# A change to a kernel

A Trainium2 kernel in Tile. Each change is traced through the code before it is run; then its result is given, and at the end why.

## The inputs

From the reference program:

~~~python
kernel_name = 'mk_xattn_seq_d4_seqx_r4_3a6ed1'
~~~

The reference program's inputs, by name, type and shape:

~~~text
x: float32 [4, 1024, 288]
ctx_1152: float32 [4, 64, 288]
mask_BxSxS2_ff0: float32 [4, 1024, 64]
L0_xattn_ln1_g: float32 [288]
L0_xattn_ln1_b: float32 [288]
L0_xattn_wq1: float32 [288, 288]
L0_xattn_bq1: float32 [288]
L0_xattn_wk1: float32 [288, 288]
L0_xattn_bk1: float32 [288]
L0_xattn_wv1: float32 [288, 288]
L0_xattn_bv1: float32 [288]
L0_xattn_wo1: float32 [288, 288]
L0_xattn_bo1: float32 [288]
L0_xattn_ln2_g: float32 [288]
L0_xattn_ln2_b: float32 [288]
L0_xattn_wq2: float32 [288, 288]
L0_xattn_bq2: float32 [288]
L0_xattn_wk2: float32 [288, 288]
L0_xattn_bk2: float32 [288]
L0_xattn_wv2: float32 [288, 288]
L0_xattn_bv2: float32 [288]
L0_xattn_wo2: float32 [288, 288]
L0_xattn_bo2: float32 [288]
L0_xattn_ln3_g: float32 [288]
L0_xattn_ln3_b: float32 [288]
L0_xattn_wfc1: float32 [1152, 288]
L0_xattn_bfc1: float32 [1152]
L0_xattn_wfc2: float32 [288, 1152]
L0_xattn_bfc2: float32 [288]
L1_xattn_Wq: float32 [288, 288]
L1_xattn_Wk: float32 [288, 288]
L1_xattn_Wv: float32 [288, 288]
L1_xattn_Wo: float32 [288, 288]
L1_xattn_Wk_vip: float32 [288, 288]
L1_xattn_Wv_vip: float32 [288, 288]
L1_xattn_Wo_vip: float32 [288, 288]
L2_xattn_ln1_g: float32 [288]
L2_xattn_ln1_b: float32 [288]
L2_xattn_Wq1: float32 [288, 288]
L2_xattn_Wk1: float32 [288, 288]
L2_xattn_Wv1: float32 [288, 288]
L2_xattn_Wo1: float32 [288, 288]
L2_xattn_bo1: float32 [288]
L2_xattn_ln2_g: float32 [288]
L2_xattn_ln2_b: float32 [288]
L2_xattn_Wq2: float32 [288, 288]
L2_xattn_Wk2: float32 [288, 288]
L2_xattn_Wv2: float32 [288, 288]
L2_xattn_Wo2: float32 [288, 288]
L2_xattn_bo2: float32 [288]
L2_xattn_ln3_g: float32 [288]
L2_xattn_ln3_b: float32 [288]
L2_xattn_Wff1: float32 [288, 2304]
L2_xattn_bff1: float32 [2304]
L2_xattn_Wff2: float32 [1152, 288]
L2_xattn_bff2: float32 [288]
L3_xattn_ln1_g: float32 [288]
L3_xattn_ln1_b: float32 [288]
L3_xattn_wq1: float32 [288, 288]
L3_xattn_bq1: float32 [288]
L3_xattn_wk1: float32 [288, 288]
L3_xattn_bk1: float32 [288]
L3_xattn_wv1: float32 [288, 288]
L3_xattn_bv1: float32 [288]
L3_xattn_wo1: float32 [288, 288]
L3_xattn_bo1: float32 [288]
L3_xattn_ln2_g: float32 [288]
L3_xattn_ln2_b: float32 [288]
L3_xattn_wq2: float32 [288, 288]
L3_xattn_bq2: float32 [288]
L3_xattn_wk2: float32 [288, 288]
L3_xattn_bk2: float32 [288]
L3_xattn_wv2: float32 [288, 288]
L3_xattn_bv2: float32 [288]
L3_xattn_wo2: float32 [288, 288]
L3_xattn_bo2: float32 [288]
L3_xattn_ln3_g: float32 [288]
L3_xattn_ln3_b: float32 [288]
L3_xattn_wfc1: float32 [1152, 288]
L3_xattn_bfc1: float32 [1152]
L3_xattn_wfc2: float32 [288, 1152]
L3_xattn_bfc2: float32 [288]
~~~

## The kernel

This version passes the check below. Parts that the changes do not touch are left out, as marked.

~~~python
import math
from contextlib import ExitStack, contextmanager
import concourse.bass as bass
import concourse.tile as tile
from concourse import mybir, bass_isa
from concourse.masks import make_identity
from concourse._compat import with_exitstack
F32 = mybir.dt.float32
BF16 = mybir.dt.bfloat16
I32 = mybir.dt.int32
AF = mybir.ActivationFunctionType
ALU = mybir.AluOpType
AX = mybir.AxisListType
PSUM = bass.MemoryType.PSUM
P = 128
B, S, C, H, D, T, FF = 4, 1024, 288, 16, 18, 64, 1152
NTB = S // P
NT = B * NTB
CK, NC3 = 96, 3
HP = 32
NG = 4
N_VIP = T - 4
MAGIC = 12582912.0
SCALE = 1.0 / math.sqrt(D)
N_TERMS = 6
EXP, GELU = "exp", "gelu"
CB = (C + N_TERMS) // NC3
class Net:
# ... lines 29 to 32 left out
        self.wk = None
# ... lines 34 to 49 left out
    def work(self, name, bufs=2):
        outer = self.wk
        with self.tc.tile_pool(name=name, bufs=bufs) as self.wk:
            yield
        self.wk = outer
    def ps2(self):
        return self.pa.tile([P, 2, 512], F32, tag="A", name="ps2")
    def ps1(self, dt=F32):
        return self.pb.tile([P, 512 if dt == F32 else 1024], dt, tag="B", name="ps1")
    def tmp(self, n, tag, dt=F32):
        return self.wk.tile([P, n], dt, tag=tag, name=tag)
# ... lines 61 to 72 left out
        st = self.stat([P, NTB, 6], "st")
# ... lines 74 to 81 left out
        nc.scalar.activation(y, y, AF.Exp, scale=-0.5)
# ... lines 83 to 115 left out
        kc = n // width
        am = self.stat([P, 1], "am")
        nc.vector.tensor_reduce(am, h, AX.X, ALU.max, apply_absolute_value=True)
        sc = self.stat([P, 1], "sc")
# ... lines 120 to 126 left out
        qT = self.wk.tile([width, kc, P], BF16, tag=f"qT{n}", name="qT")
# ... lines 128 to 143 left out
            "T": pool.tile([width, n_in // width, n_out + 1], BF16, name=f"{name}T"),
# ... lines 145 to 150 left out
    def quant_weight(self, pool, w, wd, bias, col0=0):
# ... lines 152 to 154 left out
        width, kc, _ = w["T"].shape
# ... lines 156 to 175 left out
            q = self.wk.tile([CK, n_in], BF16, tag=f"wq{n_in}", name="wq")
# ... lines 177 to 191 left out
        for vec, key in ((zw, "zw"), (nsw, "nsw")):
# ... lines 193 to 210 left out
        kc = lhs.shape[1]
# ... lines 212 to 228 left out
        ps = self.ps1()
# ... lines 230 to 233 left out
    def row_tile(self, ap, i):
        return ap[i * HP : (i + 1) * HP]
    def scores_qk(self, qT, kT, g, qt, i):
        ps = self.ps2()
# ... lines 238 to 248 left out
        for pr in range(2):
# ... lines 250 to 278 left out
        ps = self.ps1()
# ... lines 280 to 284 left out
    def pad_tile(self, pool, name, one=False):
# ... lines 286 to 301 left out
    def ctx_keys_T(self, kbd, pairs, bias=None):
# ... lines 303 to 331 left out
        ps = self.ps2()
# ... lines 333 to 374 left out
    def quant_self(self, L, w):
        tc, nc = self.tc, self.nc
        with tc.tile_pool(name=f"{L}aw", bufs=1) as wp, tc.tile_pool(name=f"{L}at", bufs=1) as at:
# ... lines 378 to 381 left out
            with tc.tile_pool(name=f"{L}an", bufs=2) as np_, self.work(f"{L}anw"):
# ... lines 383 to 385 left out
            with tc.tile_pool(name=f"{L}ep", bufs=3) as ep, self.work(f"{L}ak"):
# ... lines 387 to 394 left out
    def quant_ctx(self, L, w, ctxT, mask):
        tc, nc = self.tc, self.nc
        with ExitStack() as es:
            wp = es.enter_context(tc.tile_pool(name=f"{L}cw", bufs=1))
            ct = es.enter_context(tc.tile_pool(name=f"{L}ct", bufs=1))
# ... lines 400 to 408 left out
            kbd = ct.tile([P, B, NG, 4 * T], F32, name="kbd")
            vbd = ct.tile([P, B, 8, 2 * D], F32, name="vbd")
            nc.gpsimd.memset(vbd, 0.0)
            with tc.tile_pool(name=f"{L}cn", bufs=2) as np_, self.work(f"{L}cnw"):
# ... lines 413 to 470 left out
    def quant_ff(self, L, w, out):
        tc, nc = self.tc, self.nc
        x = self.x
        with ExitStack() as es:
# ... lines 475 to 479 left out
            with tc.tile_pool(name=f"{L}fn", bufs=1) as np_, self.work(f"{L}fnw"):
# ... lines 481 to 573 left out
    def vip_block(self, w, ctxT):
        tc, nc = self.tc, self.nc
        x = self.x
        with (
            tc.tile_pool(name="vw", bufs=1) as wp,
            tc.tile_pool(name="vt", bufs=2) as vt,
            self.work("vk"),
        ):
            wq = self.load_w(wp, w["Wq"], NG * P, "wq")
# ... lines 583 to 587 left out
            kbd = wp.tile([P, B, NG, 4 * T], F32, name="kbd")
            vbd = [wp.tile([P, B, 8, 2 * D], F32, name=f"vbd{n}") for n in range(2)]
            parts = (slice(0, N_VIP), slice(N_VIP, T))
            with tc.tile_pool(name="vn", bufs=1) as np_:
# ... lines 592 to 615 left out
            for b in range(B):
                for hf in range(2):
                    t0 = b * NTB + hf * 4
                    xT = vt.tile([CK, NC3, 512], F32, tag="xT", name="xT")
                    for j in range(4):
                        self.transpose_f32(xT[:, :, j * P : (j + 1) * P], x[:, t0 + j, :], CK, NC3)
                    qT = vt.tile([P, NG, 512], F32, tag="qT", name="qT")
# ... lines 623 to 692 left out
        nc.vector.tensor_reduce(nmn, src, AX.X, ALU.min, negate=True)
# ... lines 694 to 713 left out
        nc.scalar.activation(z, z, AF.Exp, scale=-1.0)
# ... lines 715 to 721 left out
        ps = self.ps1()
# ... lines 723 to 730 left out
    def fq_self_attn(self, w):
        tc, nc = self.tc, self.nc
        with ExitStack() as es:
# ... lines 734 to 741 left out
            with tc.tile_pool(name="f1w", bufs=1) as wp, tc.tile_pool(name="f1n", bufs=2) as np_:
# ... lines 743 to 763 left out
            sums = gp.tile([P, NT, H], F32, name="sums")
            at, ld, ep = pool("f1a", 1), pool("f1l", 2), pool("f1e", 3)
# ... lines 766 to 771 left out
                qT = at.tile([P, NG, S], F32, tag="qT", name="qT")
# ... lines 773 to 851 left out
    def fq_ctx_attn(self, w, ctxT):
        tc, nc = self.tc, self.nc
        with ExitStack() as es:
# ... lines 855 to 862 left out
            kbd = gp.tile([P, B, NG, 4 * T], F32, name="kbd")
# ... lines 864 to 866 left out
            with tc.tile_pool(name="f2n", bufs=1) as np_:
# ... lines 868 to 900 left out
            with tc.tile_pool(name="f2w", bufs=1) as wp:
                g2 = self.load_bc(wp, w["ln2_g"], C, "g2")
                b2 = self.load_bc(wp, w["ln2_b"], C, "b2")
                wq = self.load_w(wp, w["Wq2"], C, "wq")
# ... lines 905 to 919 left out
            sums = gp.tile([P, NT, H], F32, name="sums")
# ... lines 921 to 945 left out
            for t in range(NT):
# ... lines 947 to 952 left out
                nc.scalar.activation(e, ps, AF.Exp)
                pb = self.wk.tile([P, H, T], BF16, tag="exb", name="exb")
                nc.vector.tensor_scalar(pb, e, MAGIC, MAGIC, ALU.add, ALU.subtract)
                ssum = self.stat([P, H], "ssum")
                nc.vector.tensor_reduce(ssum, pb, AX.X, ALU.add)
                nc.vector.tensor_scalar(ssum, ssum, kq["zp"][:, 1:2], None, ALU.mult)
                eT = self.probs_T(pb.rearrange("p h k -> p (h k)"))
# ... lines 960 to 967 left out
    def fq_ff(self, w):
# ... lines 969 to 971 left out
        with (
            tc.tile_pool(name="f3w", bufs=1) as wp,
            tc.tile_pool(name="f3t", bufs=2) as ft,
            self.work("f3k"),
        ):
# ... lines 977 to 983 left out
            for b in range(B):
                stats = self.ln_stats(b, 1e-5)
                for hf in range(2):
                    hT = ft.tile([CK, NC3, 512], F32, tag="hT", name="hT")
                    for j in range(4):
                        h = self.ln_apply(b, hf * 4 + j, stats, g3, b3)
                        self.transpose_f32(hT[:, :, j * P : (j + 1) * P], h, CK, NC3)
                    u = ft.tile([P, nf, 512], F32, tag="u", name="u")
                    for f in range(nf):
# ... lines 993 to 1003 left out
                        nc.scalar.activation(
                            gl, ps[:, 0, :], AF.Gelu, bias=bf1[:, nf + f : nf + f + 1]
# ... lines 1006 to 1009 left out
                    for j in range(4):
                        t = b * NTB + hf * 4 + j
# ... lines 1012 to 1017 left out
        self.tc, self.nc, self.wk = net.tc, net.nc, None
        for k in ("cp", "sm", "idf", "idb", "ones", "x"):
            setattr(self, k, getattr(net, k))
class Fast(Net):
    R_MIN, R_MAX = 1e-30, 1e25
    def __init__(self, ctx, tc):
# ... lines 1024 to 1028 left out
        self.tiny = self.cp.tile([P, 1], F32, name="tiny")
        self.nc.vector.memset(self.tiny, 1e-8)
        self.nc.vector.memset(self.bad, 0.0)
    def verdict(self):
        nc = self.nc
        s = self.cp.tile([P, 1], F32, name="bads")
        nc.vector.tensor_reduce(s, self.bad, AX.X, ALU.max)
# ... lines 1036 to 1041 left out
    def psum8(self, name):
        with self.tc.tile_pool(name=f"{name}p", bufs=8, space=PSUM) as self.pb:
            yield
    def watch_range(self, lo, hi, t, name):
        nc = self.nc
        p = t.shape[0]
        ext = self.sm.tile([p, 2], F32, tag="ext", name=name)
        nc.vector.tensor_reduce(ext[:, 0:1], t, AX.X, ALU.max)
        nc.vector.tensor_reduce(ext[:, 1:2], t, AX.X, ALU.min)
        nc.vector.tensor_scalar(ext[:, 0:1], ext[:, 0:1], hi, None, ALU.is_gt)
        nc.vector.tensor_scalar(ext[:, 1:2], ext[:, 1:2], lo, None, ALU.is_lt)
        n = self.n_bad
        self.n_bad += 1
        nc.vector.tensor_tensor(self.bad[:p, n : n + 1], ext[:, 0:1], ext[:, 1:2], ALU.max)
    @staticmethod
    def weave(gens, width, every):
        gens, active, rounds = list(gens), [], 0
        while gens or active:
            if gens and len(active) < width and (rounds % every == 0 or not active):
                active.append(gens.pop(0))
            rounds += 1
            for g in list(active):
# ... lines 1064 to 1109 stand in the diff
        kc = (n + terms) // width
        if am is None:
# ... lines 1112 to 1118 stand in the diff
        for j in range(m):
            t = h[:, j, :]
            nc.vector.tensor_scalar(t, t, rs[:, j : j + 1], MAGIC, ALU.mult, ALU.add)
# ... lines 1122 to 1129 stand in the diff
        per, most = (2, kc) if kc == NC3 else (1, 5)
        for j0 in range(0, m, per):
            for c0 in range(0, kc, most):
                r = min(most, kc - c0)
                ps = self.ps1(BF16)
                for j in range(per):
                    for c in range(r):
                        k = j * r + c
                        nc.tensor.transpose(
                            ps[:width, k * P : (k + 1) * P],
                            q[:, j0 + j, (c0 + c) * width : (c0 + c + 1) * width],
                            self.idb,
                        )
                nc.scalar.copy(
                    qT[:, c0 : c0 + r, j0 * P : (j0 + per) * P].rearrange(
                        "p c (a t) -> p a c t", a=per
# ... lines 1146 to 1152 stand in the diff
    def norm_stats_of(self, t0, m, eps):
        nc = self.nc
        st = self.stat([P, NTB, 6], "st")[:, :m]
        mv = self.stat([P, NTB, 2], "mv")[:, :m]
        for j in range(m):
            nc.vector.bn_stats(st[:, j, :], self.x[:, t0 + j, :])
            nc.vector.bn_aggr(mv[:, j, :], st[:, j, :])
# ... lines 1160 to 1176 left out
    def norm_apply(self, h, t, stats, g, beta, t0=None):
        nc = self.nc
        rstd, nmr = stats
        j = t % NTB if t0 is None else t - t0
        nc.scalar.activation(
            h, self.x[:, t, :], AF.Identity, bias=nmr[:, j : j + 1], scale=rstd[:, j : j + 1]
# ... lines 1183 to 1185 left out
    def round_levels(self, h, tag):
        nc = self.nc
        _, m, n = h.shape
        sc = self.sm.tile([P, m], F32, tag=f"sc{tag}", name="sc", bufs=10)
        nc.vector.tensor_reduce(sc, h, AX.X, ALU.max, apply_absolute_value=True)
# ... lines 1191 to 1199 left out
    def turn_levels(self, q, width, qT):
        nc = self.nc
        _, m, n = q.shape
        kc = n // width
        ps = self.ps1(BF16)
        for j in range(m):
            for c in range(kc):
                k = j * kc + c
# ... lines 1208 to 1210 left out
        nc.scalar.copy(
            qT.rearrange("p c (a t) -> p a c t", a=m),
            ps[:width, : m * kc * P].rearrange("p (a c t) -> p a c t", a=m, c=kc),
        )
    def level_weight(self, pool, np_, parts, n_in, width, name, p=CK, spread=True):
        nc = self.nc
        n_out = sum(wd.shape[0] for wd, _ in parts)
        kc = n_in // width
        w = {"T": pool.tile([width, kc, n_out], BF16, name=f"{name}T")}
# ... lines 1220 to 1223 left out
        for wd, bias in parts:
            no = wd.shape[0]
            oc = no // p
            if spread:
                nc.gpsimd.dma_start(w["b"][:, col0 : col0 + no], bias.partition_broadcast(P))
# ... lines 1229 to 1232 left out
            nc.vector.tensor_reduce(mx, wn, AX.X, ALU.max)
            nc.vector.tensor_reduce(mn, wn, AX.X, ALU.min)
# ... lines 1235 to 1249 left out
            for c in range(oc):
# ... lines 1251 to 1253 left out
                q = self.wk.tile([p, n_in], BF16, tag=f"wq{n_in}", name="wq")
                nc.vector.tensor_scalar(q, t, hi[:, c : c + 1], None, ALU.min)
                for k0 in range(0, kc, 8):
                    m = min(8, kc - k0)
# ... lines 1258 to 1291 left out
    def level_pieces(self, np_, wd, n_in, width, p, put, sw, bias=None):
# ... lines 1293 to 1295 left out
        kc = (n_in + extra) // width
        per = max(1, 1152 // n_in)
# ... lines 1298 to 1303 left out
        for c0 in range(0, oc, per):
# ... lines 1305 to 1310 left out
            st = self.sm.tile([P, 6, 4], F32, tag="wps", name="wps", bufs=2)
# ... lines 1312 to 1332 left out
            for n in range(len(runs) + 1):
                now = ahead
# ... lines 1335 to 1375 left out
    def ctx_aside(self, w, ctxT, mask, cw, np_):
# ... lines 1377 to 1391 left out
        wq, wo = cw["wq"], cw["wo"]
# ... lines 1393 to 1475 left out
    def self_aside(self, w, sw, np_):
        nc = self.nc
        st = np_.tile([P, 2 * NG + 2 * NC3], F32, name="ssw")
        at = 0
# ... lines 1480 to 1495 left out
        ps = self.ps1()
# ... lines 1497 to 1504 left out
    def psum_attn(self, name):
        with (
            self.tc.tile_pool(name=f"{name}s", bufs=3, space=PSUM) as self.pa,
            self.tc.tile_pool(name=f"{name}b", bufs=2, space=PSUM) as self.pb,
        ):
            yield
    def quant_self(self, L, w, beside, ready):
        tc, nc = self.tc, self.nc
        with ExitStack() as es:
            pool = lambda name, bufs: es.enter_context(tc.tile_pool(name=name, bufs=bufs))
            wp, at = pool(f"{L}aw", 1), pool(f"{L}at", 2)
# ... lines 1516 to 1520 left out
                    m = {"T": wp.tile([CK, NC3, NG * P], BF16, name=f"w{k}1T")}
# ... lines 1522 to 1543 left out
            ep = pool(f"{L}ep", 6)
            es.enter_context(self.work(f"{L}ak"))
            ext = wp.tile([P, 2, 2 * B * NG], F32, name="sext")
# ... lines 1547 to 1574 left out
            def values(b):
                st = state[b]
# ... lines 1577 to 1593 left out
            def operands(b, g):
                st = state[b]
# ... lines 1596 to 1619 left out
            def output(b):
                a = state[b]["a"]
                now = None
                for j in range(0, NTB + 2, 2):
# ... lines 1624 to 1637 left out
                    now = ahead
# ... lines 1639 to 1661 left out
            state = {}
# ... lines 1663 to 1674 left out
            late, done = [], []
            def weigh(b, g, qh, kt, es_):
                st = state[b]
# ... lines 1678 to 1689 left out
                if done and kt == 1:
                    turn_heads()
                if kt == NTB - 1:
                    o = self.tmp(512, "oT")
                    nc.vector.tensor_copy(o, acc)
                    done.append((b, g, qh, o))
            def turn_heads():
                b, g, qh, o = done.pop()
                heads_done(b, g, qh, o)
                if (g, qh) == (NG - 1, 1):
                    side.append(output(b))
# ... lines 1701 to 1703 left out
            for b in range(B):
                state[b]["a"] = at.tile([P, NTB, C], F32, tag="a", name="a")
                for g in range(NG):
                    if g + 1 < NG:
                        side.insert(0, operands(b, g + 1))
                    elif b + 1 < B:
                        while side:
                            step()
                        side.append(operands(b + 1, 0))
                    if g == 1 and b + 1 < B:
                        side.append(levels(b + 1))
                        side.append(values(b + 1))
                    qT, kT = state[b]["qk", g]
                    for qh in range(2):
                        for kt in range(NTB):
                            pss = [self.ps2() for _ in range(2)]
                            for i in range(4):
                                nc.tensor.matmul(
                                    pss[i // 2][:, i % 2, :],
                                    lhsT=self.row_tile(kT, i)[:, kt * P : (kt + 1) * P],
                                    rhs=self.row_tile(qT, i)[:, qh * 512 : (qh + 1) * 512],
# ... lines 1725 to 1728 left out
                            for ps in pss:
                                e = ep.tile([P, 2, 512], F32, tag="e", name="e")
                                nc.scalar.activation(e, ps, AF.Exp, scale=SCALE)
                                es_.append(e)
                            late.append((b, g, qh, kt, es_))
                            if len(late) > 1:
                                weigh(*late.pop(0))
                            step()
            while late:
                weigh(*late.pop(0))
            turn_heads()
            run(spare)
            while side:
                step()
            self.watch_range(self.R_MIN, self.R_MAX, ext.rearrange("p a n -> p (a n)"), "wt")
    def stored_weight(self, pool, T_, sw, bias, name):
        nc = self.nc
        n = T_.shape[2]
        w = {"T": pool.tile(list(T_.shape), BF16, name=f"{name}T")}
        nc.sync.dma_start(w["T"], T_)
        for k, v in (("sw", sw), ("b", bias)):
            if v is None:
                continue
# ... lines 1752 to 1754 left out
    def quant_net(self, L, w, ctxT, mask, out, ready=None, vip=None):
        tc, nc = self.tc, self.nc
        with ExitStack() as es:
            pool = lambda name, bufs=1, **k: es.enter_context(
                tc.tile_pool(name=name, bufs=bufs, **k)
            )
            wp, dr = pool(f"{L}cv"), pool(f"{L}cd", space=bass.MemoryType.DRAM)
            cw = {
                "wq": {
                    "T": wp.tile([CK, NC3, NG * P], BF16, name="wq2T"),
# ... lines 1765 to 1769 left out
                "kbd": dr.tile([P, B, NG, 2 * T], F32, name="kbdd"),
# ... lines 1771 to 1781 left out
            self.quant_self(L, w, beside, ready)
# ... lines 1783 to 1791 left out
            first = next(ctx)
# ... lines 1793 to 1797 left out
            tops = fp.tile([P, NT], F32, name="tops")
            ctx_gens = [first] + [next(ctx) for _ in range(2 * B - 1)]
            cw["ext"] = rext
            ff_gens = self.ff_stage(g3, b3, w1, w2, tops, out, nb + 1)
            stages = [
                (ctx_gens, nb, lambda i, d: True, None),
                (ff_gens, nb + 1, lambda i, d: i // 2 in d[0], None),
            ]
            if vip:
# ... lines 1807 to 1816 stand in the diff
                es.enter_context(self.work(f"{L}rk"))
                parts = self.key_parts(vp)
                prep, vk = ExitStack(), []
                pk = prep.enter_context(tc.tile_pool(name="vn", bufs=1))
# ... lines 1821 to 1838 stand in the diff
            else:
                self.pb = pool(f"{L}p", 8, space=PSUM)
                es.enter_context(self.work(f"{L}rk"))
            self.run_stages(stages)
            for n, (t, what) in enumerate(
                ((rext, "wt"),) + (((ext, "vwx"),) if vip else ())
# ... lines 1845 to 1849 left out
    def ctx_stage(self, cw, g2, b2, pool, nb):
        nc = self.nc
        wq, wo, kb = cw["wq"], cw["wo"], cw["kb"]
        keys = {}
        def fetch(b):
            kbd = pool.tile([P, NG, 2 * T], F32, tag="kbd", name="kbd")
            vbd = pool.tile([P, 8, 2, HP], F32, tag="vbd", name="vbd")
            nc.sync.dma_start(kbd, cw["kbd"][:, b])
            nc.sync.dma_start(vbd, cw["vbd"][:, b])
            keys[b] = kbd, vbd
        def tokens(b, hf):
            t0 = b * NTB + hf * 4
            if hf == 0:
# ... lines 1863 to 1883 stand in the diff
                g = n
                if g < NG:
                    ps = self.ps1()
                    for k in range(NC3):
                        nc.tensor.matmul(
                            ps,
                            lhsT=wq["T"][:, k, g * P : (g + 1) * P],
                            rhs=hT[:, k, :],
                            start=(k == 0),
                            stop=(k == NC3 - 1),
# ... lines 1894 to 1903 stand in the diff
                        ps = self.ps1()
                        nc.tensor.matmul(
                            ps, lhsT=kbd[rows, g, :], rhs=qs[g][rows, :], start=True, stop=True
                        )
# ... lines 1908 to 1914 stand in the diff
                    for pr in range(2):
                        nc.tensor.matmul(
                            ps[pr * 64 : (pr + 1) * 64, :],
                            lhsT=vbd[:, 2 * g + pr].rearrange("p r d -> p (r d)"),
                            rhs=es_[g][:, pr, :],
                            start=True,
                            stop=True,
# ... lines 1922 to 1928 stand in the diff
                    for j in range(4):
                        cols = slice(j * P, (j + 1) * P)
                        nc.tensor.transpose(ps[:, cols], os_[g][:, cols], self.idf)
                    o = ps.rearrange("p (t i d) -> p t i d", t=4, i=4)
# ... lines 1933 to 1938 left out
                        ALU.mult,
                    )
                    m = (2 * b + hf) * NG + g
                    rf = r.rearrange("p t i o -> p (t i o)")
# ... lines 1943 to 1954 stand in the diff
    def ff_stage(self, g3, b3, w1, w2, tops, out, nb):
        nc = self.nc
        x = self.x
        stats = {}
# ... lines 1959 to 1974 stand in the diff
            for j in range(2):
                for n in range(3):
                    cols = slice(n * 384, (n + 1) * 384)
                    ps = self.ps1()
                    self.mm(ps[:, :384], hT[:, :, j * P : (j + 1) * P], w1["T"], n * 384, (n + 1) * 384)
                    nc.vector.tensor_tensor_reduce(
                        out=ff[:, j, cols],
                        in0=ps[:, :384],
                        in1=w1["sw"][:, cols],
                        scale=1.0,
                        scalar=-3e38,
                        op0=ALU.mult,
# ... lines 1987 to 2008 stand in the diff
        for j in range(sc.shape[1]):
            cols.append(self.tmp(P, "scol"))
            self.nc.vector.tensor_scalar(cols[j], self.ones, sc[:, j : j + 1], None, ALU.mult)
        return cols
    def over_tokens(self, sc, srep=None, cols=None):
        nc = self.nc
        m = sc.shape[1]
        ps = self.ps1()
# ... lines 2017 to 2021 left out
        if srep is None:
# ... lines 2023 to 2025 left out
    def pair_keys(self, kbd, pairs, bias=None):
        nc = self.nc
        for g in range(NG):
# ... lines 2029 to 2039 left out
            for i in range(4):
                rows = slice(i * HP, (i + 1) * HP)
                c0 = i % 2 * T
                dst = kbd[rows, :, g, c0 : c0 + T]
                src = ps[rows, : B * T].rearrange("p (b k) -> p b k", b=B)
                if bias is None:
                    nc.vector.tensor_copy(dst, src)
                else:
                    nc.vector.tensor_scalar(dst, src, bias[rows, g : g + 1], None, ALU.add)
    def prob_shift(self, gp, tp, top, sums, step):
# ... lines 2050 to 2053 left out
        r = tp.tile([P, NT * H], F32, name="rs")
# ... lines 2055 to 2062 left out
        parts = gp.tile([P, 3, NT * H], BF16, name="parts")
        for k in range(3):
            nc.vector.tensor_copy(parts[:, k, :], u)
            if k < 2:
                nc.vector.tensor_tensor(u, u, parts[:, k, :], ALU.subtract)
        return pd, parts
    def add_shift(self, qT, sp, parts, t):
        nc = self.nc
        for k in range(3):
            nc.gpsimd.tensor_copy(
                sp[:, :, D + k : D + k + 1], parts[:, k, t * H : (t + 1) * H].unsqueeze(2)
            )
        ps = self.ps1(BF16)
# ... lines 2076 to 2087 left out
        ps = self.ps1()
# ... lines 2089 to 2101 left out
    def product4(self, outs, lhs, rhs):
# ... lines 2103 to 2108 left out
        for i, o in enumerate(outs):
            nc.tensor.matmul(
                o,
                lhsT=self.row_tile(lhs(i), i)[:, 2, :],
                rhs=self.row_tile(rhs(i), i)[:, 2, :],
# ... lines 2114 to 2116 left out
    def key_parts(self, pool):
        nc = self.nc
        one = pool.tile([P, 4], F32, name="kp1")
# ... lines 2120 to 2133 left out
        sel = pool.tile([P, 2, P], F32, name="kps")
        nc.vector.memset(ind, 0.0)
        nc.vector.memset(flat, 0.0)
        for k in range(2):
# ... lines 2138 to 2143 left out
            nc.scalar.copy(sel[:, k, :], ps[:, :P])
        return ind.rearrange("p a k d s -> p a (k d s)"), sel
    def vip_aside(self, w, ctxT, vd, np_):
        nc = self.nc
        own = []
        for n, keys in enumerate((slice(0, N_VIP), slice(N_VIP, T))):
# ... lines 2150 to 2154 left out
            own.append(c)
# ... lines 2156 to 2160 left out
        def spread(dst, pairs):
# ... lines 2162 to 2172 left out
            for i in range(4):
                rows = slice(i * HP, (i + 1) * HP)
# ... lines 2175 to 2178 left out
        for g in range(NG):
            wk = [columns(n, g, f"wk{n}") for n in ("Wk", "Wk_vip")]
            wv = [columns(n, g, f"wv{n}") for n in ("Wvp", "Wv_vipp")]
            wos = []
            for n in ("Wop", "Wo_vipp"):
                wos.append(np_.tile([P, C], F32, tag=n, name=n))
                nc.sync.dma_start(wos[-1], w[n][g * P : (g + 1) * P, :])
# ... lines 2186 to 2199 stand in the diff
                for n in range(2):
                    for pr in range(2):
                        rows = slice(pr * 64, (pr + 1) * 64)
                        nc.tensor.matmul(
                            pss[pr][:, :C],
                            lhsT=ts[1 + n][rows, b, :],
                            rhs=wos[n][rows, :],
                            start=(n == 0),
                            stop=(n == 1),
                        )
# ... lines 2210 to 2251 stand in the diff
                    ps[c * 32 : (c + 1) * 32, :],
                    lhsT=ind[:, k, :],
                    rhs=e[:, 4 * k + c, :],
                    start=(k == 0),
                    stop=(k == 1),
# ... lines 2257 to 2281 stand in the diff
                    ps[:, :C],
                    lhsT=e[:, m, j * P : (j + 1) * P],
                    rhs=vo[:, m, :],
# ... lines 2285 to 2294 stand in the diff
        with ExitStack() as es:
            pool = lambda name, bufs, **k: es.enter_context(tc.tile_pool(name=name, bufs=bufs, **k))
            gp, dr = pool("f1g", 1), pool("f1d", 1, space=bass.MemoryType.DRAM)
            raw = [dr.tile([P, NTB, 3 * C], F32, name=f"raw{b}") for b in range(B)]
            rawq = [dr.tile([P, NTB, C], F32, name=f"rawq{b}") for b in range(B)]
            kept = {
                "kbd4": [P, B, NG, 4 * T], "kbd": [P, B, NG, 2 * T], "vbd": [P, B, 8, 2, HP]
            }
            keep = {k: dr.tile(n, BF16, name=f"d{k}") for k, n in kept.items()}
            mx = gp.tile([P, NT, 3], F32, name="mx")
            nmn = gp.tile([P, NT, 3], F32, name="nmn")
            qmx = gp.tile([P, NT, 1], F32, name="qmx")
            qmn = gp.tile([P, NT, 1], F32, name="qmn")
            kq = {}
            side = []
            def aside(n=1):
                while side and n:
                    if next(side[0], side) is side:
# ... lines 2313 to 2315 left out
            def context(np_):
                t = {k: np_.tile(n, BF16, name=k) for k, n in kept.items()}
                kbd4, kbd, vbd = (t[k] for k in kept)
# ... lines 2319 to 2363 left out
                for i in range(4):
                    rows = slice(i * HP, (i + 1) * HP)
# ... lines 2366 to 2368 left out
                    nc.gpsimd.tensor_copy(kbd[rows, :, :, c0 : c0 + T], src)
                    yield
                for b in range(B):
# ... lines 2372 to 2374 left out
                    for r in range(2):
                        rows = slice(r * T, (r + 1) * T)
# ... lines 2377 to 2383 left out
            with (
                self.psum("f1p"),
                tc.tile_pool(name="f1w", bufs=1) as wp,
                tc.tile_pool(name="f1n", bufs=2) as np_,
                self.work("f1k"),
            ):
# ... lines 2390 to 2393 left out
                side.append(context(wp))
# ... lines 2395 to 2419 left out
    def fq_passes(self, w, q, step, raw, rawq, qmx, qmn, side, aside):
        tc, nc = self.tc, self.nc
        with ExitStack() as es:
# ... lines 2423 to 2431 left out
            tp = tops.enter_context(tc.tile_pool(name="f1m", bufs=1))
            top = tp.tile([P, NT, H], F32, name="top")
            sums = tp.tile([P, NT, H], F32, name="sums")
            with (
                tc.tile_pool(name="f1l", bufs=3) as ld,
                tc.tile_pool(name="f1a", bufs=1) as at,
                tc.tile_pool(name="f1e", bufs=4) as ep,
                tc.tile_pool(name="f1x", bufs=3, space=PSUM) as self.pa,
                tc.tile_pool(name="f1y", bufs=2, space=PSUM) as self.pb,
            ):
# ... lines 2442 to 2473 left out
                for b in range(B):
                    ahead = levels(b + 1) if b + 1 < B else None
                    for g in range(NG):
                        for qt in range(NTB):
# ... lines 2478 to 2484 left out
                            for pr in range(2):
# ... lines 2486 to 2488 left out
                                for j, sc in enumerate(scs):
                                    nc.scalar.activation(
# ... lines 2491 to 2493 left out
                                        scale=rstep,
# ... lines 2495 to 2499 left out
            with tops:
                pd, parts = self.prob_shift(gp, tp, top, sums, step)
# ... lines 2502 to 2505 left out
            at, ot, ep = pool("f1o", 1), pool("f1q", 2), pool("f1p", 2)
# ... lines 2507 to 2592 left out
            late = []
# ... lines 2594 to 2610 left out
    def fq_tail(self, w, kq, keep, rawq, mx, nmn, beside):
        tc, nc = self.tc, self.nc
        with ExitStack() as es:
# ... lines 2614 to 2617 left out
            kt = {k: gp.tile(keep[k][1], BF16, name=k) for k in ("kbd", "vbd")}
            qb = [dr.tile([P, NG, S], BF16, name=f"qb{b}") for b in range(B)]
            with (
                self.psum8("f2"),
                tc.tile_pool(name="f2q", bufs=1) as qp,
                self.work("f2k0", 3),
            ):
# ... lines 2625 to 2628 left out
                sums = qp.tile([P, NT, H], F32, name="sums")
# ... lines 2630 to 2642 left out
                for t in range(NT):
# ... lines 2644 to 2659 left out
                    for m in range(2):
# ... lines 2661 to 2669 left out
                        nc.scalar.activation(
# ... lines 2671 to 2673 left out
                            scale=rstep,
# ... lines 2675 to 2681 left out
                pd, parts = self.prob_shift(gp, qp, top, sums, step)
# ... lines 2683 to 2700 left out
            def probs(t0):
                b, j0 = divmod(t0, NTB)
# ... lines 2703 to 2743 left out
            def forward(t0):
# ... lines 2745 to 2758 left out
                for f0 in range(0, nf, 2):
                    fs = range(f0, min(f0 + 2, nf))
                    cols = [c for f in fs for c in (nf + f, f)]
                    pss = [self.pf.tile([P, 512], F32, tag="F", name="psf") for _ in cols]
# ... lines 2763 to 2795 left out
            for t0 in range(0, NT, 4):
                gens = [probs(t0)] + ([forward(before), some(8)] if before is not None else [])
# ... lines 2798 to 2806 left out
    def scores_pair(self, qT, kT, g, qt, pr):
        pss = [self.ps2() for _ in range(2)]
# ... lines 2809 to 2819 left out
    def attend_levels(self, ep, qT, keys, v, b, qh, oT, step, late, aside):
# ... lines 2821 to 2837 left out
        for g in range(NG):
            kz = keys(g)
            for kt in range(NTB):
                pss = [self.ps2() for _ in range(2)]
# ... lines 2842 to 2857 left out
                if len(late) > 2:
                    st = late.pop(0)
# ... lines 2860 to 2862 left out
def tile_blocks(ctx: ExitStack, tc: tile.TileContext, a: dict, out: bass.AP):
# ... lines 2864 to 2873 left out
    with tc.tile_pool(name="L3sd", bufs=1, space=bass.MemoryType.DRAM) as dr:
        ready = {k: dr.tile([CK, NC3, NG * P], BF16, name=f"d{k}") for k in "qk"}
        ready |= {k: dr.tile([CK, NC3, C], BF16, name=f"d{k}") for k in "vo"}
        ready |= {f"s{k}": dr.tile([P, NG], F32, name=f"ds{k}") for k in "qk"}
        ready |= {f"s{k}": dr.tile([C], F32, name=f"ds{k}") for k in "vo"}
# ... lines 2879 to 2881 left out
    with tc.If(again > 0):
        gen = General(net)
# ... lines 2884 to 2948 left out
~~~

## The check

Each version is built for the chip and then run in the instruction-level simulator with its race detector on. The run must end, and the outputs must be finite and agree with the reference within bounds. A version can fail by a data race, a semaphore race, a deadlock, NaN or inf, wrong values, a read of memory that it has not written, or a refusal by the build. The simulator fills memory that was never written with NaN and refuses most reads of bytes that still belong to an earlier tile. Tile gives a tile its slot at its first write; tiles of one tag take their slots in the order in which the code first writes them, while other ready work may be reordered; a deadlock over slots is found when the kernel is built.

## Change 1, to the kernel above

~~~diff
--- before.py
+++ after.py
@@ -1064,46 +1064,48 @@
                 if next(g, gens) is gens:
                     active.remove(g)
     def run_stages(self, stages):
-        state = [{"gens": list(st[0]), "next": 0, "busy": 0, "done": set()} for st in stages]
-        active, mode, idle = [], None, 0
+        state = [{"next": 0, "busy": 0, "done": set()} for _ in stages]
+        active, mode, now = [], None, 0.0
         def begin():
             for st, sg in zip(state, stages):
                 while (
                     st["busy"] < sg[1]
-                    and st["next"] < len(st["gens"])
+                    and st["next"] < len(sg[0])
                     and sg[2](st["next"], [x["done"] for x in state])
                 ):
-                    active.append([st, sg, st["next"], st["gens"][st["next"]], None, 0])
+                    n = st["next"]
+                    active.append({"st": st, "sg": sg, "n": n, "at": now, "kind": None})
                     st["next"] += 1
                     st["busy"] += 1
+            active.sort(key=lambda a: stages.index(a["sg"]))
         begin()
         while active:
-            moved = False
-            for a in list(active):
-                st, sg, n, gen, want, _ = a
-                if want is not None and want != mode:
-                    a[5] += 1
-                    continue
-                moved = moved or want is not None
-                outer = self.pb, self.wk
-                if sg[3]:
-                    self.pb, self.wk = sg[3]()
-                said = next(gen, gen)
-                self.pb, self.wk = outer
-                a[4], a[5] = (None if said is gen else said), 0
-                if said is gen:
-                    active.remove(a)
-                    st["busy"] -= 1
-                    st["done"].add(n)
-            waits = [a for a in active if a[4] is not None and a[4] != mode]
-            if waits and (
-                mode is None
-                or len(waits) == len(active)
-                or max(a[5] for a in waits) > (2 if not moved else 6)
-            ):
-                mode = max(waits, key=lambda a: a[5])[4]
+            ready = [a for a in active if a["at"] <= now]
+            if not ready:
+                now = min(a["at"] for a in active)
+                continue
+            late = [a for a in ready if a["kind"] not in (None, mode)]
+            same = [a for a in ready if a["kind"] in (None, mode)]
+            if late and (not same or now - min(a["at"] for a in late) > 6.0):
+                a = min(late, key=lambda a: a["at"])
+                mode = a["kind"]
+            else:
+                a = same[0]
+            outer = self.pb, self.wk
+            if a["sg"][3]:
+                self.pb, self.wk = a["sg"][3]()
+            said = next(a["sg"][0][a["n"]], None)
+            self.pb, self.wk = outer
+            if said is None:
+                active.remove(a)
+                a["st"]["busy"] -= 1
+                a["st"]["done"].add(a["n"])
+            else:
+                now += said[0]
+                a["at"] = now + said[1]
+                a["kind"] = said[2] if len(said) > 2 else None
             begin()
-        assert all(len(st["done"]) == len(st["gens"]) for st in state)
+        assert all(len(st["done"]) == len(sg[0]) for st, sg in zip(state, stages))
     def levels(self, h, am, width, tag, terms=0, bufs=2):
         nc = self.nc
         _, m, n = h.shape
@@ -1112,7 +1114,7 @@
             am = self.stat([P, m], f"am{tag}")
             nc.vector.tensor_reduce(am, h, AX.X, ALU.max, apply_absolute_value=True)
         sc = self.sm.tile([P, m], F32, tag=f"sc{tag}", name="sc", bufs=6)
-        nc.scalar.activation(sc, am, AF.Identity, bias=self.tiny, scale=1.0 / 127.0)
+        nc.vector.tensor_scalar(sc, am, 1.0 / 127.0, 1e-8, ALU.mult, ALU.add)
         rs = self.stat([P, m], f"rs{tag}")
         nc.vector.reciprocal(rs, sc)
         q = self.wk.tile([P, m, n + terms], BF16, tag=f"q{tag}", name="q", bufs=bufs)
@@ -1122,8 +1124,7 @@
             nc.scalar.activation(q[:, j, :n], t, AF.Identity, bias=self.nmagic)
         if terms:
             self.three_parts(rs, [q[:, :, n + a : n + b] for a, b in ((0, 3), (3, 5), (5, 6))])
-        yield
-        yield
+        yield 0, 6.0 if kc == n // P else 5.0
         qT = self.wk.tile(
             [width, kc, m * P], BF16, tag=f"qT{tag}", name="qT", bufs=bufs
         )
@@ -1146,7 +1147,7 @@
                     ),
                     ps[:width, : per * r * P].rearrange("p (a c t) -> p a c t", a=per, c=r),
                 )
-            yield
+            yield 0.07 * per * kc, 1.5 if j0 + per == m else 0
         return qT, sc
     def norm_stats(self, b, eps):
         return self.norm_stats_of(b * NTB, NTB, eps)
@@ -1807,10 +1808,12 @@
                 vw = vip
                 vp = pool("vw")
                 wq = self.load_w3(vp, vw["Wq3"], NG * P, "wq")
-                ext = vp.tile([P, 2, 8], F32, name="vext")
+                ext = vp.tile([P, 2, NT // 2], F32, name="vext")
                 vd = {
                     "kbd": dr.tile([P, B, NG, 2 * T], F32, name="vkbd"),
                     "vo": dr.tile([P, B, 8, C], F32, name="vvo"),
+                    "batch": -1,
+                    "users": 0,
                 }
                 self.pb = pool(f"{L}pq", 4, space=PSUM)
                 vb = pool(f"{L}pv", 4, space=PSUM)
@@ -1821,18 +1824,16 @@
                 def vip_pools():
                     if not vk:
                         prep.close()
-                        vk.append(pool("vk"))
+                        vk.append(pool("vk", 2))
                     return vb, vk[0]
                 stages += [
                     ([self.vip_aside(vw, ctxT, vd, pk)], 1, lambda i, d: True, lambda: (vb, pk)),
                     (
                         [
-                            self.vip_tokens(b, hf, wq, vd, parts, ext)
-                            for b in range(B)
-                            for hf in range(2)
+                            self.vip_tokens(t0, wq, vd, parts, ext) for t0 in range(0, NT, 2)
                         ],
-                        1,
-                        lambda i, d: {2 * i, 2 * i + 1} <= d[1] and 0 in d[2],
+                        2,
+                        lambda i, d: i in d[1] and 0 in d[2],
                         vip_pools,
                     ),
                 ]
@@ -1863,21 +1864,20 @@
                 fetch(b)
             kbd, vbd = keys[b]
             stats = self.norm_stats_of(t0, 4, 1e-5)
-            yield
+            yield 0, 7.0
             h = self.wk.tile([P, 4, C], F32, tag="h", name="h", bufs=nb)
             for j in range(4):
                 self.norm_apply(h[:, j, :], t0 + j, stats, g2, b2, t0)
                 if j % 2:
-                    yield
-            yield
+                    yield 0, 1.0 if j == 1 else 9.0
             hT, sc = yield from self.levels(h, None, CK, "x", 0, nb)
             srep = self.wk.tile([P, 512], F32, tag="srep", name="srep", bufs=nb)
             for j in (0, 2):
                 two = sc[:, j : j + 2]
                 cols = self.scale_cols(two)
-                yield
+                yield 0, 1.0
                 self.over_tokens(two, srep[:, j * P : (j + 2) * P], cols)
-            yield
+            yield 0.8, 1.0
             a = self.wk.tile([P, 4, C], F32, tag="h", name="a", bufs=nb)
             qs, es_, os_ = {}, {}, {}
             for n in range(NG + 3):
@@ -1894,10 +1894,9 @@
                         )
                     qs[g] = self.wk.tile([P, 512], F32, tag="qcT", name="qcT")
                     nc.vector.tensor_tensor(qs[g], ps, srep, ALU.mult)
-                    yield
+                    yield 0.65, 0 if n else 1.0, EXP if n else None
                 g = n - 1
                 if 0 <= g < NG:
-                    yield EXP
                     e = es_[g] = self.wk.tile([P, 2, 512], F32, tag="ec", name="ec")
                     for pr in range(2):
                         rows = slice(pr * 64, (pr + 1) * 64)
@@ -1908,7 +1907,7 @@
                         nc.scalar.activation(
                             e[:, pr, :], ps, AF.Exp, bias=kb[:, b, g, pr : pr + 1], scale=SCALE
                         )
-                    yield
+                    yield 0.9, 0 if n > 1 else 1.0
                 g = n - 2
                 if 0 <= g < NG:
                     ps = self.ps1()
@@ -1922,7 +1921,7 @@
                         )
                     os_[g] = self.wk.tile([P, 512], F32, tag="oTc", name="oTc")
                     nc.scalar.copy(os_[g], ps)
-                    yield
+                    yield 0.9, 0.5
                 g = n - 3
                 if 0 <= g < NG:
                     ps = self.ps1()
@@ -1943,12 +1942,11 @@
                     nc.vector.tensor_reduce(cw["ext"][:, 0, m : m + 1], rf, AX.X, ALU.max)
                     nc.vector.tensor_reduce(cw["ext"][:, 1, m : m + 1], rf, AX.X, ALU.min)
                     self.add_bias(t0 + g, wo["b"])
-                    yield
+                    yield 0.8, 0.5 if n + 1 < NG + 3 else 1.5
             aT, sc = yield from self.levels(a, None, CK, "x", 0, nb)
-            yield
             for j in range(4):
                 self.level_residual(aT, sc, wo, t0 + j, j)
-                yield
+                yield 0.4, 0.0 if j < 3 else 1.5
         for b in range(B):
             for hf in range(2):
                 yield tokens(b, hf)
@@ -1959,16 +1957,14 @@
         def tokens(t0):
             if t0 % 4 == 0:
                 stats[t0] = self.norm_stats_of(t0, 4, 1e-5)
-                yield
+                yield 0, 7.0
             h = self.wk.tile([P, 2, C], F32, tag="fh", name="h", bufs=nb)
             s0 = t0 // 4 * 4
             for j in range(2):
                 self.norm_apply(h[:, j, :], t0 + j, stats[s0], g3, b3, s0)
                 self.add_bias(t0 + j, w2["b"])
-            yield
-            yield
+            yield 0, 6.0
             hT, sc = yield from self.levels(h, None, CB, "y", N_TERMS, nb)
-            yield
             ff = self.wk.tile([P, 2, FF], F32, tag="ff", name="ff", bufs=nb)
             tops3 = self.stat([P, 2, 3], "tops3")
             top = self.stat([P, 2], "top")
@@ -1987,22 +1983,23 @@
                         op1=ALU.max,
                         accum_out=tops3[:, j, n : n + 1],
                     )
-                yield
+                if j == 0:
+                    yield 1.5, 0
             nc.vector.tensor_reduce(top, tops3, AX.X, ALU.max)
             nc.vector.tensor_tensor(top, top, sc, ALU.mult)
-            yield GELU
+            yield 1.5, 2.5, GELU
             for j in range(2):
                 nc.scalar.activation(ff[:, j, :], ff[:, j, :], AF.Gelu, scale=sc[:, j : j + 1])
             am = tops[:, t0 : t0 + 2]
             nc.scalar.activation(am, top, AF.Gelu)
-            yield
+            yield 0, 3.5
             fT, fc = yield from self.levels(ff, am, P, "f", 0, nb)
             for j in range(2):
                 t = t0 + j
                 self.level_residual(fT, fc, w2, t, j)
                 if out is not None:
                     nc.sync.dma_start(out[t * P : (t + 1) * P, :], x[:, t, :])
-                yield
+                yield 1.1, 0 if j == 0 else 1.5
         return [tokens(t) for t in range(0, NT, 2)]
     def scale_cols(self, sc):
         cols = []
@@ -2186,14 +2183,13 @@
             ts = [np_.tile([P, B, 2 * T], F32, tag=f"t{n}", name=f"t{n}") for n in range(3)]
             for t in ts:
                 nc.gpsimd.memset(t, 0.0)
-            yield
-            yield
+            yield 0, 4.0
             spread(ts[0], list(zip(own, wk)))
             nc.sync.dma_start(vd["kbd"][:, :, g, :], ts[0])
-            yield
+            yield 2.6, 0
             for n in range(2):
                 spread(ts[1 + n], [(own[n], wv[n])])
-                yield
+                yield 1.3, 0 if n == 0 else 1.5
             for b in range(B):
                 vt = np_.tile([P, 2, C], F32, tag="vt", name="vt", bufs=2)
                 pss = [self.ps1() for _ in range(2)]
@@ -2210,42 +2206,57 @@
                 nc.scalar.copy(vt[:, 0, :], pss[0][:, :C])
                 nc.vector.tensor_copy(vt[:, 1, :], pss[1][:, :C])
                 nc.sync.dma_start(vd["vo"][:, b, 2 * g : 2 * g + 2, :], vt)
-                yield
-    def vip_tokens(self, b, hf, wq, vd, parts, ext):
+                yield 1.0, 0.5 if b + 1 < B or g + 1 < NG else 3.0
+    def vip_tokens(self, t0, wq, vd, parts, ext):
         nc = self.nc
         x = self.x
         ind, sel = parts
-        t0 = b * NTB + hf * 4
-        n = b * 2 + hf
-        if hf == 0:
-            kbd = self.wk.tile([P, NG, 2 * T], F32, tag="kbd", name="kbd")
-            vo = self.wk.tile([P, 8, C], F32, tag="vo", name="vo")
-            nc.sync.dma_start(kbd, vd["kbd"][:, b])
-            nc.sync.dma_start(vo, vd["vo"][:, b])
-            vd["now"] = kbd, vo
-        kbd, vo = vd["now"]
-        xT = self.wk.tile([P, 3, 512], F32, tag="xT", name="xT")
-        for j in range(4):
+        b, n, w = t0 // NTB, t0 // 2, 2 * P
+        xT = self.wk.tile([P, 3, w], F32, tag="xT", name="xT")
+        for j in range(2):
             self.width_T(xT[:, :, j * P : (j + 1) * P], x[:, t0 + j, :])
-            yield
-        qT = self.wk.tile([P, NG, 512], F32, tag="qT", name="qT")
-        pss = [self.ps1() for _ in range(NG)]
+            yield 0.9, 0 if j == 0 else 1.2
+        qT = self.wk.tile([P, NG, w], F32, tag="qT", name="qT")
+        pss = [self.ps1()[:, :w] for _ in range(NG)]
         self.product4(pss, lambda g: wq[:, :, g * P : (g + 1) * P], lambda g: xT)
         for g in range(NG):
             nc.scalar.copy(qT[:, g, :], pss[g])
-        yield
-        e = self.wk.tile([P, 8, 512], F32, tag="ev", name="ev")
-        for g in range(NG):
-            yield EXP
+        yield 3.9, 0.7, EXP
+        while vd["users"] and vd["batch"] != b:
+            yield 0, 1.0, EXP
+        if not vd["users"] and vd["batch"] != b:
+            kbd = self.wk.tile([P, NG, 2 * T], F32, tag="kbd", name="kbd", bufs=1)
+            vo = self.wk.tile([P, 8, C], F32, tag="vo", name="vo", bufs=1)
+            nc.sync.dma_start(kbd, vd["kbd"][:, b])
+            nc.sync.dma_start(vo, vd["vo"][:, b])
+            vd["now"], vd["batch"] = (kbd, vo), b
+            vd["users"] = 1
+            yield 0, 2.5, EXP
+        else:
+            vd["users"] += 1
+        kbd, vo = vd["now"]
+        e = self.wk.tile([P, 8, w], F32, tag="ev", name="ev")
+        for g0 in range(0, NG, 2):
+            pss = [self.ps1() for _ in range(2)]
+            for g in range(2):
+                for pr in range(2):
+                    rows = slice(pr * 64, (pr + 1) * 64)
+                    nc.tensor.matmul(
+                        pss[pr][:, g * w : (g + 1) * w],
+                        lhsT=kbd[rows, g0 + g, :],
+                        rhs=qT[rows, g0 + g, :],
+                        start=True,
+                        stop=True,
+                    )
             for pr in range(2):
-                rows = slice(pr * 64, (pr + 1) * 64)
-                ps = self.ps1()
-                nc.tensor.matmul(
-                    ps, lhsT=kbd[rows, g, :], rhs=qT[rows, g, :], start=True, stop=True
-                )
-                nc.scalar.activation(e[:, 2 * g + pr, :], ps, AF.Exp, scale=SCALE)
-        yield
-        ps = self.ps1()
+                nc.scalar.activation(
+                    e[:, 2 * g0 + pr : 2 * g0 + pr + 3 : 2, :],
+                    pss[pr].rearrange("p (g t) -> p g t", g=2),
+                    AF.Exp,
+                    scale=SCALE,
+                )
+            yield (0.9, 0, EXP) if g0 == 0 else (0.9, 1.0)
+        ps = self.ps1()[:, :w]
         for k in range(2):
             for c in range(4):
                 nc.tensor.matmul(
@@ -2257,25 +2268,26 @@
                 )
         r = xT[:, 0, :]
         nc.vector.reciprocal(r, ps)
-        nc.vector.tensor_reduce(ext[:, 0, n : n + 1], r, AX.X, ALU.max)
-        nc.vector.tensor_reduce(ext[:, 1, n : n + 1], r, AX.X, ALU.min)
-        yield
-        yield
+        yield 0.9, 2.3
+        pss = [self.ps1() for _ in range(4)]
         for k in range(2):
-            pss = [self.ps1() for _ in range(4)]
             for c in range(4):
                 nc.tensor.matmul(
-                    pss[c],
+                    pss[c][:, k * w : (k + 1) * w],
                     lhsT=self.row_tile(sel, c)[:, k, :],
                     rhs=self.row_tile(r, c),
                     start=True,
                     stop=True,
                 )
-            for c in range(4):
-                ep = e[:, 4 * k + c, :]
-                nc.vector.tensor_tensor(ep, ep, pss[c], ALU.mult)
-            yield
-        for j in range(4):
+        for c in range(4):
+            ep = e[:, c : c + 5 : 4, :]
+            nc.vector.tensor_tensor(
+                ep, ep, pss[c].rearrange("p (k t) -> p k t", k=2), ALU.mult
+            )
+        yield 1.0, 2.8
+        nc.vector.tensor_reduce(ext[:, 0, n : n + 1], r, AX.X, ALU.max)
+        nc.vector.tensor_reduce(ext[:, 1, n : n + 1], r, AX.X, ALU.min)
+        for j in range(2):
             ps = self.ps1()
             for m in range(8):
                 nc.tensor.matmul(
@@ -2285,10 +2297,12 @@
                     start=(m == 0),
                     stop=(m == 7),
                 )
-                if m % 4 == 3:
-                    yield
+                if m == 3:
+                    yield 1.95, 0
             xt = x[:, t0 + j, :]
             nc.vector.tensor_tensor(xt, xt, ps[:, :C], ALU.add)
+            yield 1.95, 0
+        vd["users"] -= 1
     def fq_attn(self, w, ctxT, beside):
         tc, nc = self.tc, self.nc
         x = self.x
~~~

### Trace

1. Hunks in order.
   - `run_stages`: round robin becomes a simulated clock; each yield carries (work, delay[, kind]).
   - `levels`: `sc` moves from ScalarE to VectorE; yields become tuples.
   - `quant_net`: `vext` becomes [P, 2, 16]; `vd` gains `batch` and `users`; `vk` gets bufs 2; the vip stage has 16 generators of two tiles, width 2.
   - `ctx_stage`, `ff_stage`, `vip_aside`: yields only.
   - `vip_tokens`: w = 256 columns, shared `kbd`/`vo` with bufs=1, strided slices of `e`, two column halves per PSUM tile.

2. Could the new loop end a generator early? `said = next(..., None)` treats a bare `yield` as the end. In `ctx_stage`, `ff_stage`, `vip_aside`, `vip_tokens` and `levels`, every bare yield in the changed stretches is replaced. The conditional forms parse as intended: `yield 0.65, 0 if n else 1.0, EXP if n else None` is a 3-tuple, and `yield (0.9, 0, EXP) if g0 == 0 else (0.9, 1.0)` is a tuple either way. A few lines of `vip_aside` are left out and cannot be checked. Other drivers of generators, such as `weave`, compare only against a sentinel or discard the value where printed.

3. Could the clock loop spin for ever? When nothing is ready, `now = min(...)` advances. When `same` is empty, `late` is taken and `mode` changes. A vip generator in `while vd["users"] and vd["batch"] != b: yield 0, 1.0, EXP` gets `at = now + 1.0`, so it is not ready again at once and the users' holder runs. The closure `begin` reads the current `now`. `active.remove(a)` compares dicts that differ in `n` or in `sg`, so it removes the right one.

4. Order between stages. Feed-forward token i needs `i // 2 in d[0]`: i = 0 and 1 need context token 0 (tiles 0..3), i = 15 needs token 7 (tiles 28..31). Vip token i needs `i in d[1]`, and both cover tiles 2i and 2i+1; the aside is covered by `0 in d[2]`. Exact at both ends.

5. Could feed-forward token 1 read `stats[0]` before token 0 fills it? Both would start with `kind` None. Token 0 is appended no later than token 1, the sort is stable, and `a = same[0]` takes token 0's first step, which calls `norm_stats_of`, before token 1's first. A late generator of another kind may run between, without changing their order. The same holds for `fetch(b)` with hf 0 before hf 1.

6. `levels`: `nc.vector.tensor_scalar(sc, am, 1.0 / 127.0, 1e-8, ALU.mult, ALU.add)` gives am/127 + 1e-8, as the `Identity` activation did with the tiny bias (`memset(self.tiny, 1e-8)`). Two fp32 immediates over SBUF; only a last-bit rounding can differ.

7. Space of `vk`, per partition. Before: kbd 2048 + vo 9216 + xT 6144 + qT 8192 + ev 16384 = 41984 bytes. After: 2 × (3072 + 4096 + 8192) + 2048 + 9216 = 41984. `vext` grows by 64 bytes. No pressure is added.

8. Keys shared by two tokens. Each batch has four tokens: 0..3, 4..7, and so on to 12..15. Token 0 finds users 0 and batch -1, loads, and sets users 1. Token 1 finds batch 0 and adds one. Token 4, while token 3 works, waits until `vd["users"] -= 1` reaches 0.
   Suppose token 4 reaches the test before token 3 while users is 0. It loads batch 1; token 3 then waits and reloads batch 0 from DRAM. That is slower, but the values are right. A new `kbd` is first written only after every read of the old one has been emitted, so bufs=1 never waits on a reader later in the code.

9. `xT`, `qT`, `ev` have two slots and at most two tokens are active. Token n+2 begins only after one has finished emission. A cycle over these slots finds no edge.

10. Scores. For g0 = 2, pr = 1, `e[:, 5:8:2, :]` is indices 5 and 7; those are 2·2+1 and 2·3+1, matching the matmuls for g = 0 and 1. The shape [P, 2, 256] equals the rearranged PSUM tile, which is 512 fp32, one 2 KiB bank. Both matmuls have `start=True` into one bank. Does the second harm the first? The Trainium skill (PSUM page) states that the flag clears bits, not data, and each group is a single closed matmul on disjoint columns, so the first half stays. Row tiles: pr 0 uses rows 0..63 into pss[0], pr 1 uses rows 64..127 into pss[1]. The skill warns that different row tiles may not access one bank at the same time; here each bank has one row tile.

11. Spreading the reciprocals. `pss[c]` takes row tile c for k = 0 and 1, again one row tile per bank. `e[:, c : c + 5 : 4, :]` for c = 3 is 3:8:4, indices 3 and 7, which equal 4k + c. The VectorE operation has one PSUM input, within the one-PSUM-input rule. The `ext` reductions come later, but `r` is not rewritten in between; n ends at 15 in 16 columns.

12. Sums: `ps[c * 32 : (c + 1) * 32, :]` accumulates over k with c inside. Each c is its own quadrant, and the zero region is per quadrant, so the open groups do not clear each other. The 256-column slice fits `r`.

13. PSUM slots of `vb` (4), now under two tokens. Token A yields at `if m == 3` with one bank open. Token B may then ask for four in `pss = [self.ps1()[:, :w] for _ in range(NG)]`, taking three and blocking on the fourth. Is that a cycle? A's matmuls m = 4..7 are not first writes of a new tile; they need only `e` and `vo`, both already filled. They and A's add into `xt` may go ahead of B's blocked first write, and A's bank then frees. A's next bank comes after B's in the tag's order, but A's open one does not need it. Two open banks at once need both tokens in the last loop, where no burst of four is emitted. This is the tightest place, with no cyclic edge.

14. Interleaving of context and feed-forward tokens changes, yet their widths and `bufs=nb` are unchanged. Waits on `qcT` or `scol` are released by matmuls that are themselves ready. Values of `nb` and the stat pool's depth lie in left-out lines.

15. Weighing. No certain fault appears. The riskiest new access is the four-bank burst beside another token's open accumulation, closed because A's remaining matmuls and its `nc.vector.tensor_tensor(xt, xt, ps[:, :C], ALU.add)` need nothing from B. Next is the shared `kbd`/`vo`, guarded by `while vd["users"] and vd["batch"] != b`. The forecast is that the version passes, with a slot deadlock as the main remaining possibility.

Verdict before the run: it passes the check (chance of passing: 80 in 100).

### Result

The version passed the check. It also gave the right result on a Trainium2 chip.

## Why change 1 passed

A near version failed with a data race:

~~~text
PsumBankConflict: PSUM bank conflict (core 0): PE WRITE(ps1_8402) and the earlier PE WRITE(ps1_8402) both use PSUM bank 6, partitions 0-31, and nothing orders them: the earlier instruction is PE instruction #4317 and engine PE is only synchronized with PE instructions through #4289. PSUM collision: two Tensor Engine matmuls from different row tiles (stationary operands at SBUF partitions 0 and 64, tiling mode 64x128) write the same PSUM bank quadrant (partitions 0-127 and 0-127) without ordering. The PE array runs different row tiles of one tiling mode concurrently; on trn2 this is NRT error 1004 (PSUM_COLLISION) at 4 or more fp32 columns per matmul and silently wrong sums at 1-2 columns.
[cut]
~~~

From that version to this one:

~~~diff
--- before.py
+++ after.py
@@ -2237,19 +2237,24 @@
         kbd, vo = vd["now"]
         e = self.wk.tile([P, 8, w], F32, tag="ev", name="ev")
-        for g in range(NG):
-            ps = self.ps1()
+        for g0 in range(0, NG, 2):
+            pss = [self.ps1() for _ in range(2)]
+            for g in range(2):
+                for pr in range(2):
+                    rows = slice(pr * 64, (pr + 1) * 64)
+                    nc.tensor.matmul(
+                        pss[pr][:, g * w : (g + 1) * w],
+                        lhsT=kbd[rows, g0 + g, :],
+                        rhs=qT[rows, g0 + g, :],
+                        start=True,
+                        stop=True,
+                    )
             for pr in range(2):
-                rows = slice(pr * 64, (pr + 1) * 64)
-                nc.tensor.matmul(
-                    ps[:, pr * w : (pr + 1) * w],
-                    lhsT=kbd[rows, g, :],
-                    rhs=qT[rows, g, :],
-                    start=True,
-                    stop=True,
-                )
-            nc.scalar.activation(
-                e[:, 2 * g : 2 * g + 2, :].rearrange("p k t -> p (k t)"), ps, AF.Exp, scale=SCALE
-            )
-            yield (0.5, 0, EXP) if g + 1 < NG else (0.5, 0.7)
+                nc.scalar.activation(
+                    e[:, 2 * g0 + pr : 2 * g0 + pr + 3 : 2, :],
+                    pss[pr].rearrange("p (g t) -> p g t", g=2),
+                    AF.Exp,
+                    scale=SCALE,
+                )
+            yield (0.9, 0, EXP) if g0 == 0 else (0.9, 1.0)
         ps = self.ps1()[:, :w]
         for k in range(2):
@@ -2265,19 +2270,20 @@
         nc.vector.reciprocal(r, ps)
         yield 0.9, 2.3
+        pss = [self.ps1() for _ in range(4)]
         for k in range(2):
-            for d in range(2):
-                ps = self.ps1()
-                for c in range(2 * d, 2 * d + 2):
-                    nc.tensor.matmul(
-                        ps[:, c % 2 * w : (c % 2 + 1) * w],
-                        lhsT=self.row_tile(sel, c)[:, k, :],
-                        rhs=self.row_tile(r, c),
-                        start=True,
-                        stop=True,
-                    )
-                m = 4 * k + 2 * d
-                ep = e[:, m : m + 2, :].rearrange("p k t -> p (k t)")
-                nc.vector.tensor_tensor(ep, ep, ps, ALU.mult)
-            yield 0.7, 0 if k == 0 else 1.3
+            for c in range(4):
+                nc.tensor.matmul(
+                    pss[c][:, k * w : (k + 1) * w],
+                    lhsT=self.row_tile(sel, c)[:, k, :],
+                    rhs=self.row_tile(r, c),
+                    start=True,
+                    stop=True,
+                )
+        for c in range(4):
+            ep = e[:, c : c + 5 : 4, :]
+            nc.vector.tensor_tensor(
+                ep, ep, pss[c].rearrange("p (k t) -> p k t", k=2), ALU.mult
+            )
+        yield 1.0, 2.8
         nc.vector.tensor_reduce(ext[:, 0, n : n + 1], r, AX.X, ALU.max)
         nc.vector.tensor_reduce(ext[:, 1, n : n + 1], r, AX.X, ALU.min)
~~~

The place most likely to break was the packing of two 256-column products into one PSUM tile. With `w = 2 * P`, a tile of 512 fp32 columns is one 2 KiB bank, so two matmuls now write each bank.

The near version paired by `pr`: `ps[:, pr * w : (pr + 1) * w]` took `kbd[rows, g, :]` with rows 0..63 and then 64..127. The message names that pair: two PE writes to one tile from "stationary operands at SBUF partitions 0 and 64, tiling mode 64x128", unordered. Disjoint columns did not help, because the rule goes by bank and quadrant. The Trainium skill's PSUM page states it too: different row tiles may not access one bank at the same time, and software must order them.

This version pairs by `g` instead: `pss[pr][:, g * w : (g + 1) * w]`, with `pr` choosing both the rows and the bank. Both writers of a bank are then the same row tile.

The near version's spreading loop had the same fault, with `c % 2 * w` putting row tiles 2d and 2d + 1 in one bank; the shown message does not name it. Now `pss[c][:, k * w : (k + 1) * w]` gives each row tile its own bank. The stepped slices of `e` put the halves back at 2g + pr and 4k + c.

The trace in hindsight. The forecast was right. Steps 10 and 11 decided it: each counts one row tile per bank, the property the near version lacked. Step 15 ranks the risk elsewhere, at the four-bank burst, and leaves the row-tile rule out of its weighing.

Step 13's "Two open banks at once need both tokens in the last loop, where no burst of four is emitted" holds only for accumulations left open across a yield. Counted as banks in use it does not: with A at `if m == 3`, B's score loop takes two more banks, which it reads out before its own yield. Also, B "taking three and blocking on the fourth" is one possible slot state only.

The pass settles the doubt about a slot cycle for the build. Step 2 left part of `vip_aside` unseen, and step 14 left `nb` and the stat pool unseen.

To carry over. When narrower matmuls are packed two to a PSUM bank, check that both take their stationary operand from the same row tile; disjoint columns of the bank do not make different row tiles safe.
